# Quantising the first context tiles on GpSimd instead of ScalarE and VectorE

A Trainium2 kernel in raw Bass, reviewed for correctness before it was run.

## The reference

~~~python
import numpy as np
import jax
import jax.numpy as jnp
def _softmax(x, axis=-1):
    return jax.nn.softmax(x, axis=axis)
def _gelu(x):
    return jax.nn.gelu(x, approximate=True)
def _silu(x):
    return jax.nn.silu(x)
def _sigmoid(x):
    return jax.nn.sigmoid(x)
def _layernorm(x, axis=-1, eps=1e-05):
    m = jnp.mean(x, axis=axis, keepdims=True)
    v = jnp.var(x, axis=axis, keepdims=True)
    return (x - m) / jnp.sqrt(v + eps)
def _scatter_add(tgt, idx, src, axis=0):
    return tgt.at[idx].add(src)
def _segment_sum(src, seg, n):
    return jax.ops.segment_sum(src, seg, n)
kernel_name = 'mk_xattn_ffn_d1_seqx_r2_272f84'
def setup_inputs(seed: int=0):
    np.random.seed(seed)
    _w = jnp.asarray
    def _rec_inputs():
        import jax
        import jax.numpy as jnp
        _rk = jax.random.key(seed)
        x = -0.000125 + 0.9999 * jax.random.normal(jax.random.fold_in(_rk, 1), (2, 1024, 2048), jnp.float32)
        _lenS = 1024 - jax.random.randint(jax.random.fold_in(_rk, 7), (2,), 0, max(1, 1024 // 4) + 1, jnp.int32)
        _lenS2 = 2048 - jax.random.randint(jax.random.fold_in(_rk, 8), (2,), 0, max(1, 2048 // 4) + 1, jnp.int32)
        _ctx_4096P = jax.random.normal(jax.random.fold_in(_rk, 11), (2, 16, 2048), jnp.float32)
        _ctx_4096c = jax.random.dirichlet(jax.random.fold_in(_rk, 511), 0.3 * jnp.ones((16,), jnp.float32), (2, 2048))
        _ctx_4096t = jnp.einsum('bsk,bkd->bsd', _ctx_4096c, _ctx_4096P)
        _ctx_4096t = _ctx_4096t * jax.lax.rsqrt(jnp.mean(jnp.square(_ctx_4096t)) + 1e-12) * 0.953939
        ctx_4096 = -5.72187e-05 + 0.999849 * (_ctx_4096t + 0.3 * jax.random.normal(jax.random.fold_in(_rk, 611), (2, 2048, 2048), jnp.float32))
        return (x, ctx_4096)
    x, ctx_4096 = _rec_inputs()
    def _L0_xattn_setup():
        import jax, jax.numpy as jnp
        import numpy as np
        QMIN = 0.0
        QMAX = 255.0
        def fake_quant(x, scale, zp):
            s = scale.reshape(())
            z = zp.reshape(())
            q = jnp.clip(jnp.round(x / s + z), QMIN, QMAX)
            return (q - z) * s
        key = jax.random.key(seed)
        k1, k2 = jax.random.split(key)
        B, M, K, N = (4, 1024, 2048, 2048)
        x1 = jax.random.normal(k1, (B, M, K), dtype=jnp.float32)
        x2 = jax.random.normal(k2, (B, K, N), dtype=jnp.float32)
        x1_scale = jnp.full((1,), 8.0 / 255.0, dtype=jnp.float32)
        x1_zp = jnp.full((1,), 128.0, dtype=jnp.float32)
        x2_scale = jnp.full((1,), 8.0 / 255.0, dtype=jnp.float32)
        x2_zp = jnp.full((1,), 128.0, dtype=jnp.float32)
        return {'x1': x1, 'x2': x2, 'x1_scale': x1_scale, 'x1_zp': x1_zp, 'x2_scale': x2_scale, 'x2_zp': x2_zp}
    _L0_xattn_all = _L0_xattn_setup()
    _L0_xattn_in = {k: v for k, v in _L0_xattn_all.items() if k in ('x1_scale', 'x1_zp', 'x2_scale', 'x2_zp')}
    del _L0_xattn_all
    def _L0_ffn_setup():
        import jax, jax.numpy as jnp
        import numpy as np
        B, S, D, O, E, R = (2, 2048, 2048, 2048, 8, 16)
        TOP_K = 2
        SCALING = 32.0 / 16.0
        key = jax.random.key(seed)
        k = jax.random.split(key, 6)
        x = jax.random.normal(k[0], (B, S, D), dtype=jnp.float32)
        W_base = jax.random.normal(k[1], (O, D), dtype=jnp.float32) * 0.02
        b_base = jax.random.normal(k[2], (O,), dtype=jnp.float32) * 0.02
        W_router = jax.random.normal(k[3], (E, D), dtype=jnp.float32) * 0.01
        lora_A = jax.random.normal(k[4], (E, R, D), dtype=jnp.float32) * (1.0 / np.sqrt(D))
        lora_B = jax.random.normal(k[5], (E, O, R), dtype=jnp.float32) * 0.02
        return {'x': x, 'W_base': W_base, 'b_base': b_base, 'W_router': W_router, 'lora_A': lora_A, 'lora_B': lora_B}
    _L0_ffn_all = _L0_ffn_setup()
    _L0_ffn_in = {k: v for k, v in _L0_ffn_all.items() if k in ('W_base', 'b_base', 'W_router', 'lora_A', 'lora_B')}
    del _L0_ffn_all
    return {'x': x, 'ctx_4096': ctx_4096, 'L0_xattn_x1_scale': _L0_xattn_in['x1_scale'], 'L0_xattn_x1_zp': _L0_xattn_in['x1_zp'], 'L0_xattn_x2_scale': _L0_xattn_in['x2_scale'], 'L0_xattn_x2_zp': _L0_xattn_in['x2_zp'], 'L0_ffn_W_base': _L0_ffn_in['W_base'], 'L0_ffn_b_base': _L0_ffn_in['b_base'], 'L0_ffn_W_router': _L0_ffn_in['W_router'], 'L0_ffn_lora_A': _L0_ffn_in['lora_A'], 'L0_ffn_lora_B': _L0_ffn_in['lora_B']}
def reference(x, ctx_4096, L0_xattn_x1_scale, L0_xattn_x1_zp, L0_xattn_x2_scale, L0_xattn_x2_zp, L0_ffn_W_base, L0_ffn_b_base, L0_ffn_W_router, L0_ffn_lora_A, L0_ffn_lora_B):
    import jax
    import jax.numpy as jnp
    def _L0_xattn_ref(x1, x2, x1_scale, x1_zp, x2_scale, x2_zp):
        import jax, jax.numpy as jnp
        import numpy as np
        QMIN = 0.0
        QMAX = 255.0
        def fake_quant(x, scale, zp):
            s = scale.reshape(())
            z = zp.reshape(())
            q = jnp.clip(jnp.round(x / s + z), QMIN, QMAX)
            return (q - z) * s
        q1 = fake_quant(x1, x1_scale, x1_zp)
        q2 = fake_quant(x2, x2_scale, x2_zp)
        return jnp.matmul(q1, q2)
    def _L0_ffn_ref(x, W_base, b_base, W_router, lora_A, lora_B):
        import jax, jax.numpy as jnp
        import numpy as np
        B, S, D, O, E, R = (2, 2048, 2048, 2048, 8, 16)
        TOP_K = 2
        SCALING = 32.0 / 16.0
        d = x.shape[-1]
        n_experts = W_router.shape[0]
        xf = x.reshape(-1, d)
        logits = xf @ W_router.T
        probs = jax.nn.softmax(logits, axis=-1)
        topk_p, topk_i = jax.lax.top_k(probs, TOP_K)
        topk_p = topk_p / jnp.sum(topk_p, axis=-1, keepdims=True)
        w = jnp.sum(jax.nn.one_hot(topk_i, n_experts, dtype=xf.dtype) * topk_p[..., None], axis=1)
        h = jnp.einsum('td,erd->ter', xf, lora_A)
        lora_out = jnp.einsum('ter,eor,te->to', h, lora_B, w) * SCALING
        base = x @ W_base.T + b_base
        return base + lora_out.reshape(x.shape[:-1] + (W_base.shape[0],))
    x = x + _L0_xattn_ref(_layernorm(x, axis=-1), ctx_4096, L0_xattn_x1_scale, L0_xattn_x1_zp, L0_xattn_x2_scale, L0_xattn_x2_zp)
    x = x + _L0_ffn_ref(_layernorm(x, axis=-1), L0_ffn_W_base, L0_ffn_b_base, L0_ffn_W_router, L0_ffn_lora_A, L0_ffn_lora_B)
    return x
_drawn_inputs = setup_inputs
def setup_inputs(seed=0):
    import zlib
    import numpy as np
    out = dict(_drawn_inputs(seed))
    spreads = {}
    factors = {'L0_ffn_b_base': 64.0, 'L0_ffn_W_router': 8.0, 'L0_ffn_lora_A': 8.0, 'L0_ffn_lora_B': 8.0}
    for name, (base, spread) in spreads.items():
        noise = np.random.default_rng([zlib.crc32(name.encode()), seed]).standard_normal(out[name].shape)
        drawn = base * np.exp(spread * noise) if base else spread * noise
        out[name] = jnp.asarray(drawn.astype(out[name].dtype))
    for name, factor in factors.items():
        out[name] = (out[name] * factor).astype(out[name].dtype)
    return out
~~~

## The kernel before

This version passed the check below.

Parts that the change does not touch are left out, as marked.

~~~python
import concourse.bass as bass
from concourse import mybir
from contextlib import ExitStack
FP32 = mybir.dt.float32
FP16 = mybir.dt.float16
I32 = mybir.dt.int32
U8 = mybir.dt.uint8
ALU = mybir.AluOpType
ACT = mybir.ActivationFunctionType
AX = mybir.AxisListType
P = 128
BATCH = 2
TOKENS = 1024
D = 2048
KT = D // P
JT = D // P
CH = 512
NC = TOKENS // CH
W3 = 342
NCH = 3
QW = NCH * W3
WIDTH = [W3, W3, TOKENS - 2 * W3]
NEED = [3, 6, 8]
RING = 4
NQ = 3
TT = TOKENS // P
E, R = 8, 16
AR = E * R + E
AR1 = AR + 1
EPS = 1e-5
ROUND = 1.5 * 2.0 ** 23
SQRT_D = 46.0
SCALING = 2.0
HALF = KT // 2
PAIRS = KT // 2
STEPS = BATCH * JT
GROUPS = [[0, 1, 2]] + [[n] for n in range(3, JT)] + [[JT, JT + 1]] + [[n] for n in range(JT + 2, STEPS)]
ORDER = [(n, c) for c in range(NCH) for n in range(3)]
ORDER += [(n, c) for g in GROUPS[1:] for c in range(NCH) for n in g]
POS = {nc_: i for i, nc_ in enumerate(ORDER)}
ROWS = BATCH * TT
LN_GROUPS = [(0, 1), (1, 2), (3, 2), (5, 2), (7, 2), (9, 2), (11, 2), (13, 2), (15, 1)]
LN_OF = {t0 + m: (g, m) for g, (t0, w) in enumerate(LN_GROUPS) for m in range(w)}
STATS_AT = {4: 11, 5: 12, 7: 13, 9: 14, 11: 15}
SCALE_AT = {6: 6, 10: 7, 12: 8}
STD_AT = {5: 6, 9: 7, 11: 8}
BYTES_AT = {1: 9, 3: 10, 5: 11, 7: 12, 9: 13, 11: 14, 13: 15}
LOAD_AT = {4: 11, 6: 12, 8: 13, 10: 14, 12: 15}
EXPONENT = 0x7F800000
UNITS = JT // 2
PRODUCTS = 7
HOLES = 4
W_SLOTS = 10
PLAIN = NC * JT
DIFF_AT = [2, 3, 4, 6, 7, 8, 10, 11]
FIRST_MADE = {12: (0, 1), 13: (2, 3), 14: (4,), 15: (5, 6)}
MADE = [(0, 0, 1), (1, 1, 1), (4, 2, 4), (2, 2, 4), (3, 0, 4), (5, 1, 1), (6, 3, 4)]
SUMS = (2, 3, 4, 5)
MADE_AT = {p: k for k, (p, _, _) in enumerate(MADE)}
QUARTERS = [(0, 0), (1, 1), (0, 1), (1, 0)]
TAKES = 7
QUARTER_AT = [0, 3, 5, 6]
FREED = [0, 1, 2, 3, 5, 6, 7]
def xattn_ffn(nc, x, xT, ctx, s1, z1, s2, z2, w_t, w_n, bias, ar, b_t, outT):
    es = ExitStack()
    with es:
        base = (nc.sbuf_base + 31) // 32 * 32
        at = {"top": base}
        def take(name, nbytes):
            at[name] = at["top"]
            at["top"] += (nbytes + 31) // 32 * 32
            return at[name]
        def place(name, shape, dtype, offset):
            return nc.alloc_sbuf_tensor_at(name, shape, dtype, offset=offset)
        def small(name, shape, dtype=FP32):
            n = 1
            for d in shape[1:]:
                n *= d
            return place(name, shape, dtype, take(name, n * (2 if dtype == FP16 else 4)))
        XB = [take(f"xb{b}", JT * 2 * TOKENS * 2) for b in range(BATCH)]
        Q = take("q", KT * QW * 2)
        C = take("c", 2 * KT * P * 4)
        CR = take("cr", NQ * KT * P * 2)
        CU = take("cu", KT * P)
        ACC = take("acc", TOKENS * 4)
        XT = take("xt", 3 * TOKENS * 4)
        x2p = [place(f"x2p{b}", [P, JT, 2, TOKENS], FP16, XB[b]) for b in range(BATCH)]
        q1T = [place("q1T0", [P, KT, QW], FP16, XB[1]), place("q1T1", [P, KT, QW], FP16, Q)]
        ROW_AT = [XB[0], XB[1] + KT * QW * 2]
        ROW_SLOTS = [7, 2]
# ... lines 91 to 93 left out
        ar_f = place("ar_f", [P, KT, AR], FP32, ROW_AT[1] + 2 * D * 4 + 2 * D)
        ctx_f = [place(f"ctx_f{s}", [P, KT * P], FP32, C + s * KT * P * 4) for s in range(2)]
        ctx_u = place("ctx_u", [P, KT * P], U8, CU)
        ctx_q = [place(f"ctx_q{s}", [P, KT, P], FP16, CR + s * KT * P * 2) for s in range(NQ)]
        xt = [place(f"xt{s}", [P, TOKENS], FP32, XT + s * TOKENS * 4) for s in range(3)]
        acc = place("acc", [P, TOKENS], FP32, ACC)
# ... lines 100 to 117 left out
        HW_AT = [CU, XT]
        hwT = [[place(f"hwT{b}_{h}", [P, TOKENS], FP16, HW_AT[b] + h * TOKENS * 2) for h in range(2)] for b in range(BATCH)]
        TAIL = CU + 2 * TOKENS * 2
        b_f = [place(f"b_f{s}", [P, P], FP32, TAIL + s * P * 4) for s in range(2)]
        b_p = [[place(f"b_p{s}_{h}", [P, P], FP16, TAIL + 2 * P * 4 + (2 * s + h) * P * 2) for h in range(2)] for s in range(2)]
        U_AT = [Q + 7 * CH * 8, Q + 7 * CH * 8 + CH * 4, XT + 2 * CH * 4, XT + 3 * CH * 4]
        u = [place(f"u{s}", [P, CH], FP32, U_AT[s]) for s in range(4)]
        sq = [place(f"sq{s}", [P, CH], FP32, XT + (4 + s) * CH * 4) for s in range(2)]
        SLOT_AT = [Q + n * CH * 8 for n in (6, 4, 5, 0, 1, 2)]
# ... lines 127 to 164 left out
        def pc(i):
            return par[:, i:i + 1]
        S1, Z1, S2, Z2 = pc(0), pc(1), pc(2), pc(3)
        IS1, IS2, C1, C2, D1, D2 = pc(4), pc(5), pc(6), pc(7), pc(8), pc(9)
        RC1, RC2, LO1, HI1, LO2, HI2 = pc(10), pc(11), pc(12), pc(13), pc(14), pc(15)
        S12, ND1S, ND2S, DDS, YB = pc(16), pc(17), pc(18), pc(19), pc(20)
        T0, T1, T2, NIS1 = pc(21), pc(22), pc(23), pc(24)
        xs = small("xs", [P, 2, 2])
        asc = small("asc", [P, 2])
        assert at["top"] <= nc.sbuf_usable_end, (at["top"], nc.sbuf_usable_end)
        pair = [es.enter_context(nc.psum_tensor(f"pair{i}", [P, 2 * CH], FP32)) for i in range(4)]
        bank = [pair[i // 2][:, (i % 2) * CH:(i % 2 + 1) * CH] for i in range(8)]
        scratch = nc.dram_tensor("scratch", [8, P], FP32, kind="Internal").ap()
        x_kept = nc.dram_tensor("x_kept", [JT, P, TOKENS], FP32, kind="Internal").ap()
        xd_kept = nc.dram_tensor("xd_kept", [JT, P, 2, TOKENS], FP16, kind="Internal").ap()
        nat_rows = nc.dram_tensor("nat_rows", [BATCH, 3, TOKENS], FP32, kind="Internal").ap()
        def sem(name):
            return es.enter_context(nc.semaphore(name))
        par_landed = sem("par_landed")
        par_wide = sem("par_wide")
        par_turned = sem("par_turned")
        par_copied = sem("par_copied")
        par_step = sem("par_step")
        half_landed = sem("half_landed")
        const_ready = sem("const_ready")
        ones_set = sem("ones_set")
        rows_landed = [[sem(f"rows_landed{b}_{s}") for s in range(ROW_SLOTS[b])] for b in range(BATCH)]
        ln_stat = sem("ln_stat")
        ln_newton = sem("ln_newton")
        ln_var = sem("ln_var")
        ln_std = sem("ln_std")
        ln_scale = sem("ln_scale")
        q1_bytes = sem("q1_bytes")
        q1_turned = sem("q1_turned")
        q1T_copied = sem("q1T_copied")
        bound_step = sem("bound_step")
        bound_wide = sem("bound_wide")
        bound_turned = sem("bound_turned")
        xscale_ready = sem("xscale_ready")
        ctx_landed = [sem(f"ctx_landed{s}") for s in range(2)]
        ctx_bytes = sem("ctx_bytes")
        ctx_ready = sem("ctx_ready")
        col_ready = sem("col_ready")
        col_added = sem("col_added")
        xt_landed = [sem(f"xt_landed{s}") for s in range(3)]
        x_stored = [sem(f"x_stored{s}") for s in range(3)]
        y_ready = sem("y_ready")
        y_taken = sem("y_taken")
        hi_done = sem("hi_done")
        sq_done = sem("sq_done")
        lo_done = sem("lo_done")
        acc_done = sem("acc_done")
        stat_ready = sem("stat_ready")
        ln_shift = sem("ln_shift")
        ar_landed = sem("ar_landed")
        ar_max = sem("ar_max")
        ar_scaled = sem("ar_scaled")
        ar_hi = sem("ar_hi")
        ar_lo = sem("ar_lo")
        asum_ready = sem("asum_ready")
        h_ready = sem("h_ready")
        nat_step = sem("nat_step")
        nat_std = sem("nat_std")
        route_step = sem("route_step")
        route_exp = sem("route_exp")
        hw_ready = sem("hw_ready")
        hw_step = sem("hw_step")
        nat_prev = sem("nat_prev")
        b_step = sem("b_step")
        pool_step = sem("pool_step")
        nat_ready = sem("nat_ready")
        h_step = sem("h_step")
        h_bound = sem("h_bound")
        h_spread = sem("h_spread")
        h_turned = sem("h_turned")
        h_split = sem("h_split")
        g_step = sem("g_step")
        nat_turned = sem("nat_turned")
        nat_copied = sem("nat_copied")
# ... lines 244 to 287 left out
        MEAN, VE, STD, RS, RSX, MR, SH, NSM = range(8)
        H_BANKS = [[6, 0, 1], [2, 3, 4]]
# ... lines 290 to 293 left out
        def h_turned_bank(b, c):
            return bank[(6, 0)[c] if b == 0 else (2, 3)[c]]
        def base_bank(m):
            return bank[(5, 7, 6, 0)[m % 4]]
# ... lines 298 to 301 left out
        def w_row(j, s):
            return w_r[s if j >= 2 else 0]
        def lora_bank(m):
            return bank[(1, 4)[m % 2]] if m < PLAIN else bank[(1, 4, 0)[(m - PLAIN) % 3]]
        PRODUCT_BANK = [2, 3, 5, 7, 6]
        def product_bank(i, p):
            return bank[PRODUCT_BANK[(PRODUCTS * i + p) % 5]]
        def w_of(i, p, part):
# ... lines 310 to 312 left out
            return w_slot[s - HOLES][:, part, :, :]
        first, second = slice(0, CH), slice(CH, TOKENS)
        X_OF = [(x2p[1], 0, first), (x2p[1], HALF, first), (x2p[0], 0, first), (x2p[0], HALF, second),
                (x2p[0], 0, second), (x2p[1], HALF, second), (x2p[0], HALF, first)]
        XD_AT = [2, 3, 4, 6]
# ... lines 318 to 328 left out
        OUTS = PLAIN + 4 * UNITS
        LAST = [slice(h * CH // 2, (h + 1) * CH // 2) for h in range(2)]
        LAST_BANK = [2, 3]
# ... lines 332 to 335 left out
        def _(sp):
# ... lines 337 to 346 left out
            def load_ctx(n):
                if n >= 2:
                    sp.wait_ge(ctx_bytes, n - 1)
                sp.dma_start(ctx_f[n % 2][:, :], ctx[n // JT, n % JT, :, :, :].rearrange("p k n -> p (k n)")).then_inc(ctx_landed[n % 2], 16)
            def load_xt(n):
                if n >= 3:
# ... lines 353 to 407 left out
            def rows_in(b, c):
                sp.wait_ge(nat_out, 16 * (b + 1))
                if b:
                    sp.wait_ge(u_ready, PLAIN - 2 + 2 * c)
                t = slice(c * CH, (c + 1) * CH) if b else slice(0, TOKENS)
                for m, dst in enumerate((rstdB, meanB, shiftB)):
                    sp.dma_start(dst[:, t], nat_rows[b, m:m + 1, t].to_broadcast([P, t.stop - t.start])).then_inc(spread_landed[b + c], 16)
# ... lines 415 to 422 left out
            def load_xd(k):
                if k:
                    sp.wait_ge(xd_lo, 2 * k)
                else:
                    sp.wait_ge(h_turned, 2 * NC)
                    sp.wait_ge(h_spread, 2)
# ... lines 429 to 444 left out
            def load_wq(i, s):
# ... lines 446 to 451 left out
                elif s == 2:
                    sp.wait_ge(wq_sum, 4 * i)
                else:
                    sp.wait_ge(s_lo, PRODUCTS * i)
                sp.dma_start(w_q[s][:, :, :].rearrange("p h c -> p (h c)"),
                             w_t[i + UNITS * (s // 2), :, (s % 2) * HALF:(s % 2 + 1) * HALF, :].rearrange("p k o -> p (k o)")
                             ).then_inc(wq_landed[s], 16)
            def load_b2(i):
                if i:
                    sp.wait_ge(b2_step, 4 * i)
                else:
                    sp.wait_ge(b_step, 4 * JT)
                for s in range(2):
                    j = i + UNITS * s
                    sp.dma_start(b_f[s][:, :], b_t[:, j * P:(j + 1) * P]).then_inc(b2_landed[s], 16)
            sp.wait_ge(y_ready, len(ORDER))
            load_wr(0, 0)
            load_wf(0)
# ... lines 470 to 553 left out
        def _(act):
            A = nc.scalar
# ... lines 556 to 565 left out
                g, m = LN_OF[T]
                act.wait_ge(ln_scale, g + 1)
                if T % TT >= 2:
                    act.wait_ge(q1_turned, T - 1)
                A.activation(q1u[b][T % 2][:, :].rearrange("p (m k e) -> p m e k", e=2, k=P),
                             rows[b][T % ROW_SLOTS[b]][:, :].rearrange("p (m e k) -> p m e k", e=2, k=P), ACT.Identity,
                             bias=lnt[g % 2][:, 5, m:m + 1], scale=lnt[g % 2][:, 4, m:m + 1]).then_inc(q1_bytes, 1)
            def ln_copy(T):
                b, t = T // TT, T % TT
                act.wait_ge(q1_turned, T + 1)
                A.activation(q1T[b][:, :, t * P:(t + 1) * P].rearrange("p (m e) t -> p m e t", e=2),
                             bank[6].bitcast(U8).rearrange("p (m t e) -> p m e t", m=PAIRS, e=2),
                             ACT.Identity, bias=LO1).then_inc(q1T_copied, 1)
            def ctx_bytes_of(n):
                act.wait_ge(ctx_landed[n % 2], 16 * (n // 2 + 1))
                if n >= 1:
                    act.wait_ge(ctx_ready, n)
                A.activation(ctx_u[:, :], ctx_f[n % 2][:, :], ACT.Identity, bias=Z2, scale=IS2).then_inc(ctx_bytes, 1)
            def col_add_of(n):
                act.wait_ge(col_ready, n + 1)
                act.wait_ge(y_taken, POS[n, NCH - 1] + 1)
                A.activation(xt[n % 3][:, :], xt[n % 3][:, :], ACT.Identity, bias=colt[:, n % 2:n % 2 + 1]).then_inc(col_added, 1)
            def hi_of(n):
                b, j = n // JT, n % JT
                act.wait_ge(col_added, n + 1)
                if j == 0:
                    act.wait_ge(xscale_ready, b + 1)
                A.activation(x2p[b][:, j, 0, :], xt[n % 3][:, :], ACT.Copy, scale=xs[:, b, 0:1]).then_inc(hi_done, 1)
                if b:
                    act.dma_start(x_kept[j, :, :], xt[n % 3][:, :]).then_inc(x_stored[n % 3], 16)
            def sq_of(n):
                if n >= 1:
                    act.wait_ge(acc_done, n)
                A.activation(pair[2][:, :], xt[n % 3][:, :], ACT.Square).then_inc(sq_done, 1)
            ln_std_of(0)
            ln_bytes_of(0)
            act.wait_ge(par_step, 4)
            ctx_bytes_of(0)
            ln_std_of(1)
            ln_copy(0)
            ln_bytes_of(1)
            ln_bytes_of(2)
            ln_copy(1)
            ctx_bytes_of(1)
            ln_std_of(2)
            ln_copy(2)
            ln_bytes_of(3)
            ln_bytes_of(4)
            ln_copy(3)
            ln_std_of(3)
            ctx_bytes_of(2)
            ln_copy(4)
            ln_bytes_of(5)
            ln_bytes_of(6)
            ln_copy(5)
            ln_std_of(4)
            ctx_bytes_of(3)
            ln_bytes_of(7)
            ln_copy(6)
            ln_bytes_of(TT)
            ln_copy(7)
            for n in range(STEPS):
                col_add_of(n)
                hi_of(n)
                if n == 0:
                    ln_std_of(5)
                if n in STD_AT:
                    ln_std_of(STD_AT[n])
                sq_of(n)
                if n + 4 < STEPS:
                    ctx_bytes_of(n + 4)
                if n == 0:
                    ln_copy(TT)
                if n in BYTES_AT:
                    ln_bytes_of(BYTES_AT[n])
                if n - 1 in BYTES_AT:
                    ln_copy(BYTES_AT[n - 1])
                if n == JT + 7:
                    act.wait_ge(ar_scaled, 1)
                    A.activation(ar_p[0][:, :, 0:AR], ar_f[:, :, :], ACT.Copy, scale=asc[:, 0:1]).then_inc(ar_hi, 1)
            def w_sums(j):
                if j >= 2:
                    act.wait_ge(w_bound, j - 1)
                for s in range(2):
                    act.wait_ge(wr_landed[s], 16 * (j + 1))
                    r = w_row(j, s)
                    A.activation(r[:, :], r[:, :], ACT.Copy, accum_out=wst[:, j % 2, s, 1:2]).then_inc(w_copied, 1)
                    act.wait_ge(w_copied, 2 * j + s + 1)
                    A.activation(r[:, :], r[:, :], ACT.Abs, accum_out=wst[:, j % 2, s, 0:1]).then_inc(w_summed, 1)
            def w_high(j):
                act.wait_ge(w_scaled, j + 1)
                if j >= 2:
                    act.wait_ge(g_ready, NC * (j - 1))
                for s in range(2):
# ... lines 660 to 662 left out
            def lora_of(m):
# ... lines 664 to 667 left out
                if b == 0:
                    act.wait_ge(lsc_ready, j + 1)
                    by = lsc[:, j % 4:j % 4 + 1]
                else:
                    i = j % UNITS
                    act.wait_ge(lsc2_ready, i + 1)
# ... lines 674 to 681 left out
            def s_high(i, k):
# ... lines 683 to 685 left out
                if k in SUMS:
                    act.wait_ge(wq_sum, 4 * i + SUMS.index(k) + 1)
                else:
                    act.wait_ge(wq_landed[s], 16 * (i + 1))
                if g >= W_SLOTS:
# ... lines 691 to 693 left out
                elif g >= HOLES:
                    act.wait_ge(w_lo, 2 * JT)
                    act.wait_ge(g_ready, (0, 0, 0, PLAIN - 1, PLAIN - 1, PLAIN)[g - HOLES])
                else:
                    act.wait_ge(h_ready, BATCH * TT)
                A.activation(w_of(i, p, 0), w_q[s][:, :, :], ACT.Copy, scale=usc[:, i % 2, (3 if by == 4 else 2):(4 if by == 4 else 3)]).then_inc(s_hi, 1)
            def p1_copy(i):
                act.wait_ge(product, PRODUCTS * i + 1)
# ... lines 702 to 753 left out
        def _(dve):
            V = nc.vector
# ... lines 756 to 802 left out
            def xscale(b):
# ... lines 804 to 811 left out
                V.tensor_scalar(xs[:, b, 0:1], red[:, 3:4], 2.0 ** 14, None, ALU.mult).then_inc(xscale_ready, 1)
            def ctx_ready_of(n):
                dve.wait_ge(ctx_bytes, n + 1)
                if n >= NQ:
                    dve.wait_ge(y_ready, POS[n - NQ, NCH - 1] + 1)
                V.tensor_scalar(ctx_q[n % NQ][:, :, :].rearrange("p k n -> p (k n)"), ctx_u[:, :], LO2, None, ALU.add).then_inc(ctx_ready, 1)
            def take_y(n, c):
                at = POS[n, c]
                dve.wait_ge(y_ready, at + 1)
                if c == 0:
                    dve.wait_ge(xt_landed[n % 3], 16 * (n // 3 + 1))
                else:
                    dve.wait_ge(y_taken, POS[n, c - 1] + 1)
                if c == NCH - 1:
                    if n >= 2:
                        dve.wait_ge(col_added, n - 1)
                    V.tensor_scalar(colt[:, n % 2:n % 2 + 1], bank[at % RING][:, WIDTH[c]:WIDTH[c] + 1], ND1S, None, ALU.mult).then_inc(col_ready, 1)
                t = slice(c * W3, c * W3 + WIDTH[c])
                V.scalar_tensor_tensor(xt[n % 3][:, t], bank[at % RING][:, 0:WIDTH[c]], S12, xt[n % 3][:, t], ALU.mult, ALU.add).then_inc(y_taken, 1)
            def lo_of(n):
# ... lines 832 to 835 left out
            def acc_of(n):
                b, j = n // JT, n % JT
                dve.wait_ge(sq_done, n + 1)
                if j == 0:
                    if b:
                        dve.wait_ge(stat_ready, b)
                    V.tensor_copy(acc[:, :], pair[2][:, :]).then_inc(acc_done, 1)
                else:
                    dve.wait_ge(acc_done, n)
                    V.tensor_tensor(acc[:, :], acc[:, :], pair[2][:, :], ALU.add).then_inc(acc_done, 1)
# ... lines 846 to 860 left out
            V.reciprocal(IS1, S1)
            V.reciprocal(IS2, S2)
            V.tensor_scalar(C1, Z1, ROUND, ROUND, ALU.add, ALU.subtract)
            V.tensor_scalar(C2, Z2, ROUND, ROUND, ALU.add, ALU.subtract).then_inc(par_step, 1)
            ln_stats_of(0)
            dve.wait_ge(par_step, 1)
            V.tensor_scalar(NIS1, IS1, -1.0, None, ALU.mult)
            V.tensor_scalar(C1, C1, 0.0, 255.0, ALU.max, ALU.min)
            V.tensor_scalar(C2, C2, 0.0, 255.0, ALU.max, ALU.min).then_inc(par_step, 1)
            dve.wait_ge(par_step, 2)
            ln_scale_of(0)
            V.tensor_scalar(LO1, C1, -1.0, None, ALU.mult)
            V.tensor_scalar(LO2, C2, -1.0, None, ALU.mult).then_inc(par_step, 1)
            dve.wait_ge(const_ready, 2)
            V.tensor_copy(ident16[:, :], identF[:, :]).then_inc(par_step, 1)
            ln_stats_of(1)
            ln_stats_of(2)
            for b in range(BATCH):
                V.memset(q1T[b][:, :, TOKENS:QW], 1.0)
            ln_scale_of(1)
            V.tensor_tensor(S12, S1, S2, ALU.mult)
            V.tensor_tensor(D1, Z1, C1, ALU.subtract)
            V.tensor_tensor(D2, Z2, C2, ALU.subtract)
            V.scalar_tensor_tensor(T0, Z1, -1.0, Z1, ALU.mult, ALU.max)
            V.scalar_tensor_tensor(T1, Z2, -1.0, Z2, ALU.mult, ALU.max).then_inc(par_step, 1)
            dve.wait_ge(par_step, 5)
            V.tensor_tensor(ND1S, D1, S12, ALU.mult)
            V.tensor_tensor(ND2S, D2, S12, ALU.mult)
            V.tensor_scalar(T1, T1, 255.0, None, ALU.add)
            V.tensor_tensor(T2, D1, D2, ALU.mult).then_inc(par_step, 1)
            dve.wait_ge(par_step, 6)
            V.tensor_scalar(ND1S, ND1S, -1.0, None, ALU.mult)
            V.tensor_scalar(ND2S, ND2S, -1.0, None, ALU.mult)
            V.scalar_tensor_tensor(T0, T0, 255.0, T1, ALU.add, ALU.mult)
            V.tensor_scalar(DDS, T2, S12, float(D), ALU.mult, ALU.mult).then_inc(par_step, 1)
            dve.wait_ge(par_step, 7)
            V.tensor_scalar(T0, T0, S12, float(D), ALU.mult, ALU.mult).then_inc(par_step, 1)
            dve.wait_ge(par_step, 8)
            V.scalar_tensor_tensor(YB, T0, -1.0, T0, ALU.mult, ALU.max).then_inc(par_step, 1)
            dve.wait_ge(par_step, 9)
            ctx_ready_of(0)
            ln_stats_of(3)
            ln_stats_of(4)
            ln_scale_of(2)
            ctx_ready_of(1)
            ln_stats_of(5)
            ln_stats_of(6)
            take_y(0, 0)
            take_y(1, 0)
            ln_scale_of(3)
            ctx_ready_of(2)
            ln_stats_of(7)
            ln_stats_of(TT)
            take_y(2, 0)
            ln_scale_of(4)
            bound(0)
            def ar_bound():
                V.memset(ar_p[0][:, :, AR:AR1], 1.0)
                V.memset(ar_p[1][:, :, AR:AR1], 0.0)
                dve.wait_ge(ar_landed, 16)
                V.tensor_reduce(red[:, 0:1], ar_f[:, :, :], AX.XY, ALU.max, apply_absolute_value=True).then_inc(ar_max, 1)
                dve.wait_ge(ar_max, 1)
                V.tensor_scalar(red[:, 1:2], red[:, 0:1], 1e-30, None, ALU.max).then_inc(ar_max, 1)
                dve.wait_ge(ar_max, 2)
                V.tensor_copy(spread[:, 0:P], red[:, 1:2].to_broadcast([P, P])).then_inc(bound_wide, 1)
            def ar_scale():
                dve.wait_ge(bound_turned, 3)
                V.tensor_reduce(red[:, 2:3], bound_bank(2), AX.X, ALU.max).then_inc(ar_max, 1)
                dve.wait_ge(ar_max, 3)
                V.tensor_scalar(red[:, 2:3].bitcast(I32), red[:, 2:3].bitcast(I32), EXPONENT, None, ALU.bitwise_and).then_inc(ar_max, 1)
                dve.wait_ge(ar_max, 4)
                V.reciprocal(red[:, 3:4], red[:, 2:3])
                V.tensor_scalar(asc[:, 1:2], red[:, 2:3], 2.0 ** -14, None, ALU.mult).then_inc(ar_max, 1)
                dve.wait_ge(ar_max, 5)
                V.tensor_scalar(asc[:, 0:1], red[:, 3:4], 2.0 ** 14, None, ALU.mult).then_inc(ar_scaled, 1)
            def ar_low():
                dve.wait_ge(ar_hi, 1)
                V.scalar_tensor_tensor(ar_p[1][:, :, 0:AR], ar_f[:, :, :], asc[:, 0:1],
                                       ar_p[0][:, :, 0:AR], ALU.mult, ALU.subtract).then_inc(ar_lo, 1)
            ln_stats_of(TT + 1)
            take_y(0, 1)
            xscale(0)
            take_y(1, 1)
            take_y(2, 1)
            take_y(0, 2)
            ctx_ready_of(3)
            ln_stats_of(TT + 2)
            take_y(1, 2)
            lo_of(0)
            take_y(2, 2)
            ln_scale_of(5)
            acc_of(0)
            ctx_ready_of(4)
            lo_of(1)
            acc_of(1)
            for n in range(3, STEPS):
                if n == JT + 1:
                    take_y(n, 1)
                    xscale(1)
                    take_y(n - 1, 2)
                    ctx_ready_of(n + 2)
                    take_y(n, 2)
                    lo_of(n - 1)
                    acc_of(n - 1)
                    continue
                if n + 2 < STEPS:
                    ctx_ready_of(n + 2)
                take_y(n, 0)
                if n in SCALE_AT:
                    ln_scale_of(SCALE_AT[n])
                lo_of(n - 1)
                if n == JT:
                    take_y(n + 1, 0)
                else:
                    take_y(n, 1)
                acc_of(n - 1)
                if n == JT:
                    take_y(n, 1)
                else:
                    take_y(n, 2)
                if n in STATS_AT:
                    ln_stats_of(STATS_AT[n])
                if n == JT - 1:
# ... lines 984 to 1035 left out
            def natural(b):
                g = slice(b * TT, (b + 1) * TT)
                v = 4 * b - 1
                dve.wait_ge(h_ready, (b + 1) * TT)
# ... lines 1040 to 1132 left out
            def h_split_of(b):
# ... lines 1134 to 1136 left out
                for c in range(NC):
                    t = slice(c * CH, (c + 1) * CH)
                    n = NC * b + c
                    dve.wait_ge(h_turned, n + 1)
# ... lines 1141 to 1160 left out
            def out_base(m):
                b, j, c = out_at(m)
                t = slice(c * CH, (c + 1) * CH)
                o = u[m % 4]
                if m in (0, PLAIN, PLAIN + 1):
                    dve.wait_ge(spread_landed[m - PLAIN + 1 if m else 0], 16 * 3)
                if b == 0:
                    if m >= 4:
# ... lines 1169 to 1174 left out
                    V.scalar_tensor_tensor(o[:, :], x2p[0][:, j, 0, t], xs[:, 0, 1:2], o[:, :], ALU.mult, ALU.add).then_inc(u_step, 1)
                else:
                    dve.wait_ge(xr_landed[m % 4], 16 * ((m - PLAIN) // 4 + 1))
                    v = 3 * PLAIN + 2 * (m - PLAIN)
# ... lines 1179 to 1181 left out
            def out_end(m, src, by):
                b, j, c = out_at(m)
                t = slice(c * CH, (c + 1) * CH)
                o, s = u[m % 4], sq[m % 2]
                dve.wait_ge(lora_taken, m + 1)
# ... lines 1187 to 1189 left out
                dve.wait_ge(g_step, m + 1)
                dve.wait_ge(u_step, 3 * (m + 1) if b == 0 else 3 * PLAIN + 2 * (m - PLAIN + 1))
                V.scalar_tensor_tensor(o[:, :], s[:, :], bias_s[:, j:j + 1], o[:, :], ALU.add, ALU.add).then_inc(u_ready, 1)
            def plain_out(m):
# ... lines 1194 to 1219 left out
            def quarter_sum(i, k):
                at = SUMS.index(k)
                if at == 0:
                    dve.wait_ge(wq_landed[2], 16 * (i + 1))
                    dve.wait_ge(wq_landed[3], 16 * (i + 1))
                else:
                    dve.wait_ge(wq_sum, 4 * i + at)
                if at:
# ... lines 1228 to 1232 left out
                elif at == 2:
                    ins = V.tensor_tensor(w_q[0][:, :, :], w_q[3][:, :, :], w_q[2][:, :, :], ALU.subtract)
                else:
                    ins = V.tensor_tensor(w_q[1][:, :, :], w_q[1][:, :, :], w_q[2][:, :, :], ALU.subtract)
                ins.then_inc(wq_sum, 1)
            def s_low(i, k):
                p, s, by = MADE[k]
                dve.wait_ge(s_hi, PRODUCTS * i + k + 1)
                V.scalar_tensor_tensor(w_of(i, p, 1), w_q[s][:, :, :], usc[:, i % 2, (3 if by == 4 else 2):(4 if by == 4 else 3)],
                                       w_of(i, p, 0), ALU.mult, ALU.subtract).then_inc(s_lo, 1)
            def make(i, k):
# ... lines 1244 to 1273 left out
            def last_unit():
                i = UNITS - 1
                m, by = OUTS - 1, usc[:, i % 2, 4:5]
                b, j, c = out_at(m)
                t = slice(c * CH, (c + 1) * CH)
                o, s = u[m % 4], sq[m % 2]
                quarter_out(i, 0)
# ... lines 1281 to 1300 left out
                for h in range(2):
                    t = slice(c * CH + LAST[h].start, c * CH + LAST[h].stop)
                    dve.wait_ge(last_half[h], 1)
                    V.scalar_tensor_tensor(s[:, LAST[h]], bank[LAST_BANK[h]][:, LAST[h]], by, rstdB[:, t], ALU.mult, ALU.mult).then_inc(last_step, 1)
# ... lines 1305 to 1325 left out
                    make(0, k)
            b2_of(0)
            for i in range(UNITS):
                more = i + 1 < UNITS
                if more:
                    unit_scale(i + 1)
                if i:
                    quarter_out(i - 1, 3)
                else:
                    plain_out(PLAIN - 1)
                if not more:
                    last_unit()
                    break
                make(i + 1, 0)
                make(i + 1, 1)
                quarter_out(i, 0)
                make(i + 1, 2)
                take(i, 1)
                make(i + 1, 3)
                make(i + 1, 4)
                take(i, 2)
                make(i + 1, 5)
                quarter_out(i, 1)
                make(i + 1, 6)
                quarter_out(i, 2)
                b2_of(i + 1)
        @block.gpsimd
        def _(pool):
            G = nc.gpsimd
            G.memset(identF[:, :], 1.0).then_inc(pool_step, 1)
            pool.wait_ge(pool_step, 1)
            G.affine_select(out=identF[:, :], in_=identF[:, :], pattern=[[-1, P]], compare_op=ALU.is_equal, fill=0.0,
                            base=0, channel_multiplier=1).then_inc(const_ready, 1)
            G.memset(lower[:, :, :], 1.0).then_inc(pool_step, 1)
            pool.wait_ge(pool_step, 2)
            G.affine_select(out=lower[:, :, :], in_=lower[:, :, :], pattern=[[1, E], [-1, E]], compare_op=ALU.is_gt, fill=0.0,
                            base=0, channel_multiplier=0).then_inc(const_ready, 1)
            def roundtrip(src, done, value, row, out_sem, in_sem, count):
                a = src.shape[1]
                pool.wait_ge(done, value)
                pool.dma_start(scratch[row:row + a, :].rearrange("r p -> (r p)").rearrange("(p a) -> p a", a=a), src).then_inc(out_sem, 16)
                pool.wait_ge(out_sem, count)
                pool.dma_start(spread[:, 0:a * P], scratch[row:row + a, :].rearrange("r p -> (r p)").rearrange("(o q) -> o q", o=1).to_broadcast([P, a * P])).then_inc(in_sem, 16)
            for j in range(JT):
                roundtrip(w_max[:, :], w_bound, j + 1, 4, w_out, w_in, 16 * (j + 1))
        @block.tensor
        def _(pe):
            M = nc.tensor
            pe.wait_ge(const_ready, 1)
            pe.wait_ge(par_wide, 1)
            for i in range(4):
                ins = M.transpose(bank[0][:, i:i + 1], acc[0:1, i * P:(i + 1) * P], identF[0:1, 0:1])
            ins.then_inc(par_turned, 1)
            pe.wait_ge(par_step, 4)
            def turn(T):
                b = T // TT
                pe.wait_ge(q1_bytes, T + 1)
                if T >= 1:
                    pe.wait_ge(q1T_copied, T)
                dst = bank[6].bitcast(FP16)
                for m in range(PAIRS):
                    ins = M.transpose(dst[:, m * P:(m + 1) * P], q1w[b][T % 2][:, m * P:(m + 1) * P], ident16[:, :])
                ins.then_inc(q1_turned, 1)
            def row_sum(T):
                b, t = T // TT, T % TT
                pe.wait_ge(q1T_copied, T + 1)
                for k in range(KT):
                    ins = M.matmul(bank[7][:, T:T + 1], q1T[b][:, k, t * P:(t + 1) * P], ones16[:, 0:1], start=(k == 0), stop=(k == KT - 1))
                return ins
            def chunk(n, c):
                b, at = n // JT, POS[n, c]
                if c == 0:
                    pe.wait_ge(ctx_ready, n + 1)
                pe.wait_ge(q1T_copied, b * TT + NEED[c])
                if at >= RING:
                    pe.wait_ge(y_taken, at - RING + 1)
                for k in range(KT):
                    ins = M.matmul(bank[at % RING][:, 0:W3], ctx_q[n % NQ][:, k, :], q1T[b][:, k, c * W3:(c + 1) * W3],
                                   start=(k == 0), stop=(k == KT - 1))
                ins.then_inc(y_ready, 1)
            def stat_sums(b):
                pe.wait_ge(acc_done, (b + 1) * JT)
# ... lines 1408 to 1442 left out
            row_sum(7)
            pe.wait_ge(par_step, 5)
            chunk(0, 2)
            turn(TT)
            chunk(1, 2)
            chunk(2, 2)
            for n in range(3, STEPS):
# ... lines 1450 to 1470 left out
                if n - 2 in BYTES_AT:
                    T = BYTES_AT[n - 2]
# ... lines 1473 to 1513 left out
            def plain_tile(m):
                b, j, c = out_at(m)
                t = slice(c * CH, (c + 1) * CH)
                if c == 0 and m < PLAIN:
                    pe.wait_ge(w_lo, 2 * j + 2)
# ... lines 1519 to 1539 left out
            def multiply(i, p):
# ... lines 1541 to 1548 left out
                elif g >= 5:
                    pe.wait_ge(c_taken, TAKES * (i if p == 6 else i - 1) + FREED[(p + 2) % PRODUCTS])
                for k in range(HALF):
                    for q, (wh, xh) in enumerate(((0, 0), (0, 1), (1, 0))):
# ... lines 1553 to 1565 left out
            def quarter_lora(i, q):
# ... lines 1567 to 1572 left out
                elif m == PLAIN + 2:
                    pe.wait_ge(g_taken, PLAIN)
                else:
                    pe.wait_ge(lora_taken, m - 2)
                lora(m, h, 1, slice(c * CH, (c + 1) * CH))
            for m in range(PLAIN):
                plain_tile(m)
            for i in range(UNITS):
# ... lines 1581 to 1588 left out
                if i + 1 < UNITS:
                    multiply(i, 5)
                    quarter_lora(i, 3)
                    multiply(i, 6)
                else:
                    quarter_lora(i, 3)
                    multiply(i, 5)
                    multiply_last()
def kernel(**inputs):
# ... lines 1598 to 1603 left out
    W = g["L0_ffn_W_base"]
# ... lines 1605 to 1618 left out
    for name, a in arrays.items():
        a = np.ascontiguousarray(a)
        feeds[f"in_{name}"] = a
        args.append(nc.dram_tensor(f"in_{name}", a.shape, mb.dt.from_np(a.dtype), kind="ExternalInput").ap())
    args.append(nc.dram_tensor("outT", (D, BATCH * TOKENS), mb.dt.float32, kind="ExternalOutput").ap())
# ... lines 1624 to 1628 left out
~~~

## The change

The change takes quantisation of the first four context tiles (`POOL_CTX = 4`) off ScalarE and VectorE, which are busy with the LayerNorm prologue, and gives it to the idle GpSimd engine. For each tile GpSimd scales and shifts the fp32 context into `ctx_u` as bytes in four quarters. It then subtracts the rounded zero point from each quarter into the fp16 tile `ctx_q`. The existing semaphores `ctx_bytes` and `ctx_ready` keep their meaning, so the loader, the matmuls and the later tiles on the old path are unchanged.

~~~diff
--- before.py
+++ after.py
@@ -33,8 +33,9 @@
 SCALING = 2.0
 HALF = KT // 2
 PAIRS = KT // 2
 STEPS = BATCH * JT
+POOL_CTX = 4
 GROUPS = [[0, 1, 2]] + [[n] for n in range(3, JT)] + [[JT, JT + 1]] + [[n] for n in range(JT + 2, STEPS)]
 ORDER = [(n, c) for c in range(NCH) for n in range(3)]
 ORDER += [(n, c) for g in GROUPS[1:] for c in range(NCH) for n in g]
 POS = {nc_: i for i, nc_ in enumerate(ORDER)}
@@ -202,8 +203,9 @@
         bound_turned = sem("bound_turned")
         xscale_ready = sem("xscale_ready")
         ctx_landed = [sem(f"ctx_landed{s}") for s in range(2)]
         ctx_bytes = sem("ctx_bytes")
+        ctx_rounded = sem("ctx_rounded")
         ctx_ready = sem("ctx_ready")
         col_ready = sem("col_ready")
         col_added = sem("col_added")
         xt_landed = [sem(f"xt_landed{s}") for s in range(3)]
@@ -599,28 +601,24 @@
                 A.activation(pair[2][:, :], xt[n % 3][:, :], ACT.Square).then_inc(sq_done, 1)
             ln_std_of(0)
             ln_bytes_of(0)
             act.wait_ge(par_step, 4)
-            ctx_bytes_of(0)
             ln_std_of(1)
             ln_copy(0)
             ln_bytes_of(1)
             ln_bytes_of(2)
             ln_copy(1)
-            ctx_bytes_of(1)
             ln_std_of(2)
             ln_copy(2)
             ln_bytes_of(3)
             ln_bytes_of(4)
             ln_copy(3)
             ln_std_of(3)
-            ctx_bytes_of(2)
             ln_copy(4)
             ln_bytes_of(5)
             ln_bytes_of(6)
             ln_copy(5)
             ln_std_of(4)
-            ctx_bytes_of(3)
             ln_bytes_of(7)
             ln_copy(6)
             ln_bytes_of(TT)
             ln_copy(7)
@@ -897,19 +895,16 @@
             V.tensor_scalar(T0, T0, S12, float(D), ALU.mult, ALU.mult).then_inc(par_step, 1)
             dve.wait_ge(par_step, 8)
             V.scalar_tensor_tensor(YB, T0, -1.0, T0, ALU.mult, ALU.max).then_inc(par_step, 1)
             dve.wait_ge(par_step, 9)
-            ctx_ready_of(0)
             ln_stats_of(3)
             ln_stats_of(4)
             ln_scale_of(2)
-            ctx_ready_of(1)
             ln_stats_of(5)
             ln_stats_of(6)
             take_y(0, 0)
             take_y(1, 0)
             ln_scale_of(3)
-            ctx_ready_of(2)
             ln_stats_of(7)
             ln_stats_of(TT)
             take_y(2, 0)
             ln_scale_of(4)
@@ -942,9 +937,8 @@
             xscale(0)
             take_y(1, 1)
             take_y(2, 1)
             take_y(0, 2)
-            ctx_ready_of(3)
             ln_stats_of(TT + 2)
             take_y(1, 2)
             lo_of(0)
             take_y(2, 2)
@@ -1359,8 +1353,26 @@
             G.memset(lower[:, :, :], 1.0).then_inc(pool_step, 1)
             pool.wait_ge(pool_step, 2)
             G.affine_select(out=lower[:, :, :], in_=lower[:, :, :], pattern=[[1, E], [-1, E]], compare_op=ALU.is_gt, fill=0.0,
                             base=0, channel_multiplier=0).then_inc(const_ready, 1)
+            def ctx_of(n):
+                pool.wait_ge(ctx_landed[n % 2], 16 * (n // 2 + 1))
+                if n >= NQ:
+                    pool.wait_ge(y_ready, POS[n - NQ, NCH - 1] + 1)
+                for q in range(4):
+                    c = slice(q * CH, (q + 1) * CH)
+                    ins = G.tensor_scalar(ctx_u[:, c], ctx_f[n % 2][:, c], IS2, Z2, ALU.mult, ALU.add)
+                    ins.then_inc(ctx_rounded if q < 3 else ctx_bytes, 1)
+                for q in range(4):
+                    if q < 3:
+                        pool.wait_ge(ctx_rounded, 3 * n + q + 1)
+                    else:
+                        pool.wait_ge(ctx_bytes, n + 1)
+                    ins = G.tensor_scalar(ctx_q[n % NQ][:, 4 * q:4 * q + 4, :].rearrange("p k n -> p (k n)"), ctx_u[:, q * CH:(q + 1) * CH], LO2, None, ALU.add)
+                ins.then_inc(ctx_ready, 1)
+            pool.wait_ge(par_step, 3)
+            for n in range(POOL_CTX):
+                ctx_of(n)
             def roundtrip(src, done, value, row, out_sem, in_sem, count):
                 a = src.shape[1]
                 pool.wait_ge(done, value)
                 pool.dma_start(scratch[row:row + a, :].rearrange("r p -> (r p)").rearrange("(p a) -> p a", a=a), src).then_inc(out_sem, 16)
~~~

## The check

The check is the build for the chip, then a run in the instruction-level simulator with its race detector on. The run must end, and the outputs must be finite and agree with the reference within bounds. The ways it can end:

A. it passes
B. a data race: two accesses to the same memory (SBUF, PSUM or DRAM) that nothing orders, a PSUM bank conflict among them
C. a semaphore race: a wait that different increments can meet, or an increment or clear that is not ordered with a wait and can change what the wait sees
D. deadlock or hang: instructions wait on each other for ever, whether the build finds the cycle, the simulator stops, or the run times out
E. NaN or inf turns up in an output or on the way
F. wrong values: finite, but they differ from the reference by more than the check allows
G. a read of memory that was never written or still holds another tile's data, or an access out of bounds
H. the build refuses the kernel: no space, an operand or instruction that the hardware rules do not allow, or a check of the builder such as low-precision accumulation
I. the chip stops the program with an error

## The review, before the run

**Counts on the shared semaphores.** GpSimd raises `ctx_bytes` once per tile (only for `q == 3`) and `ctx_ready` once per tile, so both stand at 4 after its loop. ScalarE's first remaining call is `ctx_bytes_of(n + 4)` at n = 0. It waits `ctx_ready` ≥ 4, so its increment to 5 follows all of GpSimd's. VectorE's first remaining call is `ctx_ready_of(4)`, which waits `ctx_bytes` ≥ 5. The two producers of each semaphore are therefore ordered. Tiles 5 and up come from `ctx_ready_of(n + 2)` with n from 3, so no tile is missed or done twice.

**`ctx_rounded`.** There are three increments per tile and the waits are `3 * n + q + 1`. For n = 3, q = 2 that is 12, exactly the total. Quarter 3 waits on `ctx_bytes` ≥ n + 1. Each same-engine read of `ctx_u` follows a completion wait on its write.

**`ctx_f` reuse.** `load_ctx(n)` waits `ctx_bytes` ≥ n − 1, raised by the last quarter of tile n − 2. Quarters 0 to 2 are earlier on the same in-order engine. VectorE code already relies on that, since `V.reciprocal(IS1, S1)` is published by a later `par_step`. `ctx_landed[n % 2]` is awaited at 16, 16, 32, 32, which is right.

**`ctx_q` reuse.** Tile 3 rewrites slot 0 after `y_ready` ≥ `POS[0, 2] + 1` = 7. The chunks of tile 0 sit at positions 0, 3 and 6, so all are done.

**`ctx_u` reuse.** This is the ordering that deserves a close look. Tile 1 rewrites quarter 0 with no wait on tile 0's second pass, which read it four instructions earlier. It is a write after read on one in-order engine, with the same partitions on the same Q7 core. The Trainium skill's page on the GPSIMD engine warns about reading partitions that another core wrote, which is not this case. ScalarE's later writes are behind `ctx_ready` ≥ 4.

**Parameters.** `pool.wait_ge(par_step, 3)` covers `IS2` (step 1) and `LO2` (step 3). `Z2` is an input of step 1.

**Orderings that the removed waits used to give.** VectorE no longer learns of ScalarE's progress through `ctx_bytes`, so `lnt[g % 2]` could be overwritten too early. The scale and bias of group g are written in `ln_scale_of(g)`, which needs `ln_std_of(g)`. ScalarE issues that after `ln_bytes_of` of group g − 2: `ln_std_of(2)` follows tiles 0 to 2, `ln_std_of(3)` follows 3 and 4, and `ln_std_of(4)` follows 5 and 6. That closes it. The ones columns of `q1T` are used only in chunk c = 2, behind `pe.wait_ge(par_step, 5)`. Bank 0's parameter read precedes `par_step`. The helper bodies of `ln_stats_of` and the row loads are not shown.

**Deadlock.** GpSimd posts both `const_ready` increments before it waits for `par_step`. ScalarE waits for `ctx_ready` ≥ 4 only after `col_add_of(0)`, which already needs `y_taken` ≥ 7. So `chunk(0, 2)` is done and GpSimd can finish tile 3. The `roundtrip` loop comes later and feeds nothing here.

**Shapes and space.** Four slices of 512 cover 2048, and `4 * q:4 * q + 4` of `ctx_q` is the same 512 elements. No new SBUF is taken, and only one semaphore is added.

**Numerics.** The quantiser relies on the fp32 to uint8 conversion to round and to saturate. That was established on ScalarE and is now asked of GpSimd. Context values reach beyond ±4, so saturation matters. ScalarE's affine is a single-rounding FMA. The new form multiplies and then adds, close to the reference's `x / s + z`, and can move only values almost on a tie. This conversion deserves the least trust, because no shown line proves it for this engine. A `tensor_scalar` with two fp32 pointer scalars and a byte output looks legal, as nothing touches PSUM.

Chances: A 66%, B 12%, C 2%, D 3%, E 1%, F 10%, G 1%, H 4%, I 1%.

Forecast: A

## The result

The version failed with a data race.

~~~text
RaceCondition: Single-core race (core 0)
WRITE(ctx_u_73) without proper synchronization with prior op READ(ctx_u_73) which is Pool instruction #14, but this WRITE is only synchronized with Pool instructions through #13.
Prior Instruction I-5179 :  PL TensorScalarPtr wait:S[ctx_rounded]>=1 out=[dt.float16@ctx_q0_74_set:[[2048, 128], [1, 512]]] in=[dt.uint8@ctx_u_73_set:[[2048, 128], [1, 512]], dt.float32@par_148_set+14:[[25, 128], [1, 1]]] op0=AluOpType.add reverse0=False op1=AluOpType.bypass reverse1=False apply_transpose=False is_tensor_scalar_addr=False is_scalar_tensor_tensor=False is_tensor_tensor_scan=False negate_second_output=False 
Current Instruction I-5187 :  PL TensorScalarPtr wait:S[ctx_landed1]>=16 out=[dt.uint8@ctx_u_73_set:[[2048, 128], [1, 512]]] in=[dt.float32@ctx_f1_72_set:[[2048, 128], [1, 512]], dt.float32@par_148_set+5:[[25, 128], [1, 1]], dt.float32@par_148_set+3:[[25, 128], [1, 1]]] op0=AluOpType.mult reverse0=False op1=AluOpType.add reverse1=False apply_transpose=False is_tensor_scalar_addr=False is_scalar_tensor_tensor=False is_tensor_tensor_scan=False negate_second_output=False  update:S[ctx_rounded]++1
~~~

## The repair

A later version passed the same check. Against the failing version:

~~~diff
--- before.py
+++ after.py
@@ -1350,18 +1350,20 @@
             pool.wait_ge(pool_step, 1)
             G.affine_select(out=identF[:, :], in_=identF[:, :], pattern=[[-1, P]], compare_op=ALU.is_equal, fill=0.0,
                             base=0, channel_multiplier=1).then_inc(const_ready, 1)
             G.memset(lower[:, :, :], 1.0).then_inc(pool_step, 1)
             pool.wait_ge(pool_step, 2)
             G.affine_select(out=lower[:, :, :], in_=lower[:, :, :], pattern=[[1, E], [-1, E]], compare_op=ALU.is_gt, fill=0.0,
                             base=0, channel_multiplier=0).then_inc(const_ready, 1)
             def ctx_of(n):
                 pool.wait_ge(ctx_landed[n % 2], 16 * (n // 2 + 1))
+                if n:
+                    pool.wait_ge(ctx_ready, n)
                 if n >= NQ:
                     pool.wait_ge(y_ready, POS[n - NQ, NCH - 1] + 1)
                 for q in range(4):
                     c = slice(q * CH, (q + 1) * CH)
                     ins = G.tensor_scalar(ctx_u[:, c], ctx_f[n % 2][:, c], IS2, Z2, ALU.mult, ALU.add)
                     ins.then_inc(ctx_rounded if q < 3 else ctx_bytes, 1)
                 for q in range(4):
                     if q < 3:
                         pool.wait_ge(ctx_rounded, 3 * n + q + 1)
~~~

## Why

The fault is a missing wait in `ctx_of`, between one tile's reads of `ctx_u` and the next tile's writes of it. Both are on GpSimd, in the single buffer `ctx_u`.

The two instructions in the message can be counted out. The prior one waits `S[ctx_rounded]>=1`. The wait value in the code is `3 * n + q + 1`, which is 1 only for n = 0, q = 0, so it is tile 0's second-pass read of the first 512 bytes. The current one waits `S[ctx_landed1]>=16`, reads `ctx_f1` and writes `ctx_u` at offset 0. The wait `16 * (n // 2 + 1)` on slot `n % 2` gives that for n = 1, so it is tile 1's first-pass write of quarter 0.

GpSimd's order around that place is:

1. It issues tile 0's four writes of `ctx_u`. Three raise `ctx_rounded` and the last raises `ctx_bytes`.
2. It issues tile 0's four reads. They wait in turn for `ctx_rounded` 1, 2 and 3 and for `ctx_bytes` 1. Only the last read carries an increment, `ins.then_inc(ctx_ready, 1)`.
3. It waits for `ctx_landed[1]` and issues tile 1's write of quarter 0.

The furthest Pool instruction whose completion has been awaited by step 3 is tile 0's fourth write, through `pool.wait_ge(ctx_bytes, n + 1)`. The next Pool instruction is the read of quarter 0. That matches "only synchronized with Pool instructions through #13" with the read as #14; the printed parts do not confirm the absolute numbers.

The wait on `ctx_landed1` adds nothing. It is raised by the load of tile 1, and `load_ctx` waits for nothing when n is below 2. The `ctx_ready` increment does mark the reads' completion, but nothing in `ctx_of` waits for it before tile 1's writes.

The path that was replaced had this guard. `ctx_bytes_of` says `if n >= 1:` and `act.wait_ge(ctx_ready, n)` before it overwrites `ctx_u`. There the writer was ScalarE and the reader VectorE. With both passes on one engine the wait was not carried over.

The repair adds only two lines, `if n:` and `pool.wait_ge(ctx_ready, n)`. For n = 1, 2 and 3 the wait holds the first write until tile n − 1's last read has completed. GpSimd alone raises `ctx_ready` up to 4, because VectorE's first remaining `ctx_ready_of(4)` needs `ctx_bytes` ≥ 5 and ScalarE reaches that only after `ctx_ready` ≥ 4. The value n can therefore be met only by the intended increment. The increment also stands before the wait in GpSimd's own code, so the wait cannot deadlock on itself.

One increment on the fourth read was enough for all four: the checker takes the awaited completion of a later Pool compute instruction as covering the earlier ones. This is a real ordering edge and does not merely silence the report. No other line of the repair changes.

The failing run stops at its first report, so it shows only the pair for quarter 0 and tiles 0 and 1. By the code the same gap exists for the other quarters and for tile 2's writes after tile 1's reads. Tile 3's writes were already ordered: they follow the wait for `y_ready` ≥ 7, and `chunk(2, 0)`, one of those seven chunks, waits for `ctx_ready` ≥ 3. The repaired version passed, so no other race, count or value fault that the check can see remained. A finer repair with one completion signal per quarter read is not run.

## On a chip

Harm on a chip is not shown. The Trainium skill's GPSIMD page says that a waiting instruction is gated by completion while the next Pool instruction is not, and its measured stale reads concern partitions that a different core wrote. Here each core rewrites its own 16 partitions, and the page has a core start the next instruction once it has finished its share of the last, so on that page this pair may well be harmless; no chip run of it is shown.

## The review in hindsight

The review found the exact pair and then excused it: "Tile 1 rewrites quarter 0 with no wait on tile 0's second pass, which read it four instructions earlier. It is a write after read on one in-order engine, with the same partitions on the same Q7 core." It assumed that issue order on one engine counts as ordering for the race detector. It also turned a chip warning about different cores into a licence for the same core, while the question was the simulator's check.

It had relied on a different rule two paragraphs earlier for `ctx_f`. There an awaited increment on a later instruction proves the earlier ones done. For `ctx_u` no increment on tile 0's reads or on a later GpSimd instruction was awaited before tile 1's write.

The code showed the gap. `ctx_bytes_of` guards the same buffer with `act.wait_ge(ctx_ready, n)`, and GpSimd's own setup puts `pool.wait_ge(pool_step, 1)` between a memset and an in-place select on the same tile. Listing the waits before tile 1's write gives `ctx_bytes` ≥ 1 as the last one on GpSimd work, and the write that raises it precedes every read.

The place it trusted least, the byte conversion on GpSimd, stayed unchanged in the version that passed. B was given 12%.

## What to carry to other kernels

When a producer and a consumer on two engines are merged onto one, carry over every wait of the old pair, including the one that frees the buffer for the next trip. As this run shows for GpSimd, in explicitly synchronised code the race detector does not accept program order on one engine as ordering for a write after a read between two compute instructions; a wait must cover the completion of that read or of a later compute instruction on the same engine, or an explicit drain of that engine must stand between the two. For each reused buffer, write down the last awaited increment before the overwrite and check that the instruction carrying it does not precede the last read.
